# A change to a kernel

A Trainium2 kernel in raw Bass. Each change is traced through the code before it is run; then its result is given, and at the end why.

## The inputs

From the reference program:

~~~python
kernel_name = 'mk_decoder_postln_d1_seqx_r4_4f60dd'
~~~

The reference program's inputs, by name, type and shape:

~~~text
x: float32 [4, 512, 256]
ctx_1024: float32 [4, 512, 256]
L0_attn_q_w: float32 [256, 256]
L0_attn_k_w: float32 [256, 256]
L0_attn_v_w: float32 [256, 256]
L0_attn_b_w: float32 [4, 256]
L0_attn_convq_w: float32 [256, 4]
L0_attn_convk_w: float32 [256, 4]
L0_attn_convv_w: float32 [256, 4]
L0_attn_fir_s: float32 [4, 64, 3]
L0_attn_fir_l: float32 [4, 64, 31]
L0_attn_fir_wd: float32 [4, 64, 64]
L0_attn_g1_w: float32 [512, 316]
L0_attn_g1_b: float32 [512]
L0_attn_g2_w: float32 [20, 512]
L0_attn_g2_b: float32 [20]
L0_attn_value_bias: float32 [4]
L0_attn_log_temp: float32 [4]
L0_attn_floor_logit: float32 [4]
L0_attn_onorm_w: float32 [64]
L0_attn_o_w: float32 [256, 256]
L0_xattn_Wq: float32 [256, 256]
L0_xattn_bq: float32 [256]
L0_xattn_Wk: float32 [256, 256]
L0_xattn_bk: float32 [256]
L0_xattn_Wv: float32 [256, 256]
L0_xattn_bv: float32 [256]
L0_xattn_Wo: float32 [256, 256]
L0_xattn_bo: float32 [256]
L0_ffn_w_gate: int32 [768, 256]
L0_ffn_w_up: int32 [768, 256]
L0_ffn_w_down: int32 [256, 768]
~~~

## The kernel

This version passes the check below. Parts that the changes do not touch are left out, as marked.

~~~python
from contextlib import ExitStack
import numpy as np
import concourse.bass as bass
from concourse import mybir
F32 = mybir.dt.float32
I32 = mybir.dt.int32
F32R = mybir.dt.float32r
ALU = mybir.AluOpType
ACT = mybir.ActivationFunctionType
AX = mybir.AxisListType
P = 128
B, L, D = 4, 512, 256
H, DK = 4, 64
# ... lines 14 to 17 left out
CONV_K, FIR_S, FIR_L, FIR_W = 4, 3, 31, 64
# ... lines 19 to 31 left out
PADS = 15
def shape_constants():
    i = np.arange(P)
    c = {}
    c["ident"] = np.eye(P)
# ... lines 37 to 73 left out
class Signal:
    def __init__(self, sem, per_round, base=0):
        self.sem, self.n, self.base = sem, per_round, base
    def at(self, rnd, k):
        return rnd * self.n + (self.base + k)
    def two_before(self, rnd):
        return rnd * self.n + (self.base - self.n)
def carve(arena, sizes, at=0):
# ... lines 82 to 101 left out
    for t in range(TT):
        dve.wait_ge(sig[summed].sem, sig[summed].at(b, t // 2 + 1))
        v.bn_stats(buf["ln"][:, t, :], x[:, t, :]).then_inc(sig["ln_st"].sem, 1)
    dve.wait_ge(sig["ln_st"].sem, sig["ln_st"].at(b, TT))
    v.memset(scratch, 0.0)
    for t in range(TT):
        v.bn_aggr(buf["mv"][:, t, :], buf["ln"][:, t, :]).then_inc(sig["ln_st"].sem, 1)
    dve.wait_ge(sig["ln_st"].sem, sig["ln_st"].at(b, 2 * TT))
    v.tensor_scalar(buf["ve"], buf["mv"][:, :, 1], 1e-5, None, ALU.add).then_inc(sig["ln_st"].sem, 1)
def norm_apply(dve, b, x, buf, sig, dst, done):
    dve.wait_ge(sig["ln_rs"].sem, sig["ln_rs"].at(b, 1))
    for t in range(TT):
        dve.tensor_scalar(dst(t), x[:, t, :], buf["mv"][:, t, 0:1], buf["rs"][:, t:t + 1], ALU.subtract,
                          ALU.mult).then_inc(sig[done].sem, 1)
def layer(nc, dr, out):
    ctx = ExitStack()
    with ctx:
        def sb(name, shape, dt=F32):
            return ctx.enter_context(nc.sbuf_tensor(name, shape, dt))
        def signals(stage, names, free, pair=False):
            return {n: Signal(nc.alloc_semaphore(name=f"{n}_{stage}"), k, (k * pair + 1) if n in free else 0)
                    for n, k in names.items()}
        def give_back(*of):
            nc.clear_and_free_semaphores([x.sem for sig in of for x in sig])
        banks = ctx.enter_context(nc.psum_tensor("bank", [P, 8, 512], F32))
        bank = [banks[:, i, :] for i in range(8)]
        def next_at():
            return (nc.sbuf_base + 31) // 32 * 32
        def rounded(name, width, at):
            return nc.alloc_sbuf_tensor_at(name, [P, width], F32R, offset=at)[:, :]
        first_ctx_in = Signal(ctx.enter_context(nc.semaphore("first_ctx_in")), 0)
        first_ceo = Signal(ctx.enter_context(nc.semaphore("first_ceo")), 0)
        v_win_at = next_at()
        v_win = sb("v_win", [P, 2, BT, D])
        short = sb("short", [P, BT, D])
        delta = sb("delta", [P, BT, D])
        arena_at = next_at()
        arena = sb("arena", [P, 30624])
        const_shapes = {n: a.shape[1] for n, a in shape_constants().items() if n not in LATE_CONST}
        const = {n: sb("c_" + n, [P, w]) for n, w in const_shapes.items()}
        ident = const["ident"]
        levels = const["levels"][:, :].rearrange("p (k c) -> p k c", k=LEVELS - 1)
        late = carve(v_win[:, :, :, :].rearrange("p two t c -> p (two t c)"), {
            "dft": (2, 4 * P), "idft": (4, HALF), "xq_w": (KT, D), "xkv_w": (KT, 2 * D), "xo_w": (KT, D),
            "ffn_int": (2, KT * HID)})
        FFN_INT = 2 * 4 * P + 4 * HALF + KT * D + KT * 2 * D + KT * D
        late.update(carve(arena, {"not_dc": (2, XH), "is_dc": (2, XH), "dc_row": (1, P)}, at=30416))
        dft, idft, xq_w, xkv_w, xo_w = (late[n] for n in ("dft", "idft", "xq_w", "xkv_w", "xo_w"))
        not_dc, is_dc, dc_row = (late[n] for n in ("not_dc", "is_dc", "dc_row"))
        qkv_at = next_at()
        qkv_w = sb("qkv_w", [P, KT, 3 * D])
        ffn = [late["ffn_int"][:, 0, :], late["ffn_int"][:, 1, :], qkv_w[:, :, :].rearrange("p k n -> p (k n)")]
        first_ctx, ceo_0 = ffn[2][:, 2 * D:6 * D].rearrange("p (t c) -> p t c", t=TT), ffn[2][:, 0:4 * D]
        ffn_w = [rounded("w_gate", KT * HID, v_win_at + 4 * FFN_INT), rounded("w_up", KT * HID, v_win_at + 4 * (FFN_INT + KT * HID)),
                 rounded("w_down", KT * HID, qkv_at)]
        wg, wu = (w.rearrange("p (k n) -> p k n", k=KT) for w in ffn_w[0:2])
        wd = ffn_w[2].rearrange("p (k n) -> p k n", k=MF)
        stats = sb("stats", [P, BT, NG, 3, H])
        unused = sb("unused", [P, 2, DK])
        def stat_of(b, n, s):
            return stats[:, bass.ds(b * TT, TT), n, s, :]
        ffn_in = Signal(ctx.enter_context(nc.semaphore("ffn_in")), 0)
        ffn_ready = Signal(ctx.enter_context(nc.semaphore("ffn_ready")), 0)
        beta_w = sb("beta_w", [P, KT, COLS])
        conv_w = sb("conv_w", [P, 6, CONV_K])
        short_w = sb("short_w", [P, KT, FIR_S])
        g1x_w = carve(arena, {"g1x_w": (KT, GH)}, at=B * NJ * D)["g1x_w"]
        g1s_w = sb("g1s_w", [P, GH])
        g1_bias = sb("g1_bias", [P, GH // P])
        g2_w = sb("g2_w", [P, GH // P, COLS])
        onorm = sb("onorm", [P, 1])
        ow_w = sb("ow_w", [P, KT, D])
        xq_b = sb("xq_b", [P, D])
        xkv_b = sb("xkv_b", [P, 2 * D])
        xo_b = sb("xo_b", [P, D])
        g2_bias = sb("g2_bias", [P, NG * H])
        gate_par = sb("gate_par", [P, 3, H])
        inv_temp = sb("inv_temp", [P, H])
        inv_temp5 = sb("inv_temp5", [P, H, NG])
        floor = sb("floor", [P, H])
# ... lines 182 to 187 stand in the diff
        loaded = Signal(ctx.enter_context(nc.semaphore("loaded")), 0)
        ready = Signal(ctx.enter_context(nc.semaphore("ready")), 0)
        scratch = sb("scratch", [P, 1])[:]
        n_loads = [0]
        WL = B * NJ * D
        filtered = arena[:, 0:WL].rearrange("p (f t c) -> p f t c", f=2, c=D)
        SHORT, DELTA, PLAIN, WIDE, LONG = range(NG)
        TOEP = 2 * DK * PIECE
        toep = [arena[:, WL + i * TOEP:WL + (i + 1) * TOEP].rearrange("p (f c) -> p f c", c=PIECE) for i in range(TOEP_BUFS)]
        A2 = carve(arena, {
            "xT": (KT, L), "kq": (2, 4, L), "k_tok": (2, TT, D), "v_sc": (TT, D),
            "above": (TT, 2, KT, DK), "cross": (TT, 2, KT, DK), "atT": (TT, 2, KT, P), "X": (TT, 2, KT, DK),
            "XT": (TT, 2, P), "Z": (2, 2, 4, DK // 2), "full": (TT, 2, KT, P),
            "S": (2, KT, P), "ss": (32,), "ks": (16,), "C": (16,), "root": (TT, H), "rn": (2, 2 * TT, H), "th": (16,),
            "v_piece": (2, PIECE, B * NJ), "fir_s": (4, DK)},
            at=WL + TOEP_BUFS * TOEP)
        s2 = signals(2, {
            "xT_in": 16, "proj": 4, "tap_last": 4, "conv": 12, "silu": 4, "squares": 2, "beta_mm": 1, "beta_rows": 1, "beta_rows_out": 1, "ssq_mm": 1, "q_rows": 1, "q_rows_out": 1,
            "k_turned": 2, "k_out": 2, "beta_th": 1, "beta_out": 1, "ss_eps": 1, "norms": 2, "c_steps": 5,
            "k_scaled": 2, "k_back": 2, "kT_out": 2, "gram": 2, "cross_out": 2,
            "attn_mm": 2, "attn_out": 4, "v_scaled": 1, "z_mm": 10, "z_out": 10, "w_mm": 10, "x_out": 24,
            "x_turned": 10, "xt_out": 12, "end_mm": 6, "full_out": 6, "ks_mm": 3, "r_out": 3,
            "u_mm": 4, "u_out": 4, "s_mm": 3, "s_out": 3, "o_mm": 4, "o_out": 4, "squared": 0, "job_red": 0, "rows_sq": 0, "rows_red": 0, "corner": 0,
            "v_copied": 1, "fir_mm": 1, "windows_out": 1, "turn_mm": 1, "fir_out": 1}, ())
        toep_in = [ctx.enter_context(nc.semaphore(f"toep_in{i}")) for i in range(TOEP_BUFS)]
        heads = const["heads"][:, :].rearrange("p (m c) -> p m c", m=KT)
        by_token = lambda x: x.rearrange("p (t c) -> p t c", t=TT)
        def load_keys_xT(sp, b):
            sp.dma_start(A2["xT"], dr["xT"][b].rearrange("(k p) t -> p k t", p=P)).then_inc(s2["xT_in"].sem, 16)
        def load_toep(sp, piece):
            i = piece % TOEP_BUFS
            for f in range(2):
                src = dr[("toep_w", "toep_l")[f]][piece]
                src = bass.AP(src.tensor, src.offset, [[PIECE, P], [1, DK * PIECE]])
                sp.dma_start(toep[i][:, f * DK:(f + 1) * DK, :].rearrange("p f c -> p (f c)"), src).then_inc(toep_in[i], 16)
        at1 = WL + TOEP_BUFS * TOEP + KT * L
        A1 = [carve(arena, {"xT": (KT, L), "acc": (KT, L), "sh": (KT, L), "v_sq": (KT, L), "sh_sq": (KT, L), "rows": (P,)},
                    at=at1 + u * 5248) for u in range(2)]
        vT = [carve(arena, {"vT": (KT, DK + L)}, at=at1 + 2 * 5248 + b * KT * (DK + L))["vT"] for b in range(B)]
        s1 = signals(1, {
            "xT_in0": 16, "xT_in1": 16, "proj": 2, "tap_last": 2, "conv": 6, "silu": 2, "v_turned": 4, "sh_turned": 2,
            "v_out": 4, "sh_out": 2, "sh_conv": 6, "v_squared": 2, "sh_squared": 2, "sums": 1, "rows_out": 1, "rows_turned": 1,
            "sums_out": 1, "pads": 0}, ())
        def tap_one(nc, acc, src, m, j):
            return nc.vector.scalar_tensor_tensor(out=acc[:, j:L], in0=src[:, 0:L - j],
                                                  scalar=conv_w[:, m, CONV_K - 1 - j:CONV_K - j], in1=acc[:, j:L],
                                                  op0=ALU.mult, op1=ALU.add)
        v_bank, sums_bank = (lambda n: bank[n % 3]), bank[3]
        first_kq, key_bank = A2["kq"][:, 0, :, :], (lambda m: bank[m % 3])
        with nc.Block() as block:
            @block.sync
            def _(sp):
                def load_xT(b):
                    sp.dma_start(A1[b % 2]["xT"], dr["xT"][b].rearrange("(k p) t -> p k t", p=P))\
                        .then_inc(s1[f"xT_in{b % 2}"].sem, 16)
                def load(dst, src):
# ... lines 244 to 257 stand in the diff
                load(beta_w[:, :, 0:H], dr["b_wT"].rearrange("(k p) n -> p k n", p=P))
                load(g2_w[:, :, 0:NG * H], dr["g2_wT"].rearrange("(k p) n -> p k n", p=P))
                load(onorm[0:DK, :], dr["onorm"].rearrange("(p a) -> p a", a=1))
                load(onorm[DK:P, :], dr["onorm"].rearrange("(p a) -> p a", a=1))
                load(ow_w[:], dr["o_wT"].rearrange("(k p) n -> p k n", p=P))
                load(xq_b[0:1, :], dr["xq_b"].rearrange("(a n) -> a n", a=1))
                load(xkv_b[0:1, :], dr["xkv_b"].rearrange("(a n) -> a n", a=1))
# ... lines 265 to 273 stand in the diff
            @block.tensor
            def _(pe):
                turned_bank = lambda w: bank[4 + w % 2]
                def project(n):
                    b, m = n // KT, n % KT
                    if m == 0:
                        pe.wait_ge(s1[f"xT_in{b % 2}"].sem, s1[f"xT_in{b % 2}"].at(b // 2, 16))
                    if n >= 3:
                        pe.wait_ge(s1["conv"].sem, 3 * (n - 2))
                    for k in range(KT):
                        i = nc.tensor.matmul(v_bank(n)[:], qkv_w[:, k, (m + 4) * P:(m + 5) * P], A1[b % 2]["xT"][:, k, :],
                                             start=(k == 0), stop=(k == KT - 1))
                    i.then_inc(s1["proj"].sem, 1)
                def turn_v(b):
                    pe.wait_ge(s1["silu"].sem, s1["silu"].at(b, 2))
                    for w in range(4):
                        if b or w >= 2:
                            pe.wait_ge(s1["v_out"].sem, 4 * b + w - 1)
                        for j in range(2):
                            for k in range(KT):
                                c = (2 * w + j) * DK
                                i = nc.tensor.transpose(turned_bank(w)[:, j * D + k * P:j * D + (k + 1) * P],
                                                        vT[b][:, k, c:c + P], ident[:])
                        i.then_inc(s1["v_turned"].sem, 1)
                def turn_short(b):
                    pe.wait_ge(s1["sh_conv"].sem, s1["sh_conv"].at(b, 6))
                    for i2 in range(2):
                        if b:
                            pe.wait_ge(s1["sh_out"].sem, s1["sh_out"].at(b - 1, i2 + 1))
                        for t in range(2):
                            for k in range(KT):
                                i = nc.tensor.transpose(bank[6 + i2][:, t * D + k * P:t * D + (k + 1) * P],
                                                        A1[b % 2]["sh"][:, k, (2 * i2 + t) * P:(2 * i2 + t + 1) * P], ident[:])
                        i.then_inc(s1["sh_turned"].sem, 1)
                def head_sums(b):
                    if b == 0:
                        pe.wait_ge(loaded.sem, 16 * n_loads[0])
                    pe.wait_ge(s1["v_squared"].sem, s1["v_squared"].at(b, 2))
                    pe.wait_ge(s1["sh_squared"].sem, s1["sh_squared"].at(b, 2))
                    if b:
                        pe.wait_ge(s1["sums_out"].sem, s1["sums_out"].at(b - 1, 1))
                    a1 = A1[b % 2]
                    rows = (a1["sh"], a1["sh_sq"], vT[b][:, :, DK:], a1["v_sq"])
                    for j in range(4):
                        for m in range(KT):
                            for t in range(TT):
                                i = nc.tensor.matmul(sums_bank[COLS * t:COLS * (t + 1), 0:P], heads[:, m, 12 - 4 * j:12 - 4 * j + COLS],
                                                     rows[j][:, m, t * P:(t + 1) * P], start=(j == 0 and m == 0),
                                                     stop=(j == 3 and m == KT - 1))
                    i.then_inc(s1["sums"].sem, 1)
                def turn_sums(b):
                    pe.wait_ge(s1["rows_out"].sem, s1["rows_out"].at(b, 1))
                    nc.tensor.transpose(sums_bank[:, P:2 * P], A1[b % 2]["rows"], ident[:]).then_inc(s1["rows_turned"].sem, 1)
# ... lines 327 to 332 stand in the diff
                    for k in range(KT):
# ... lines 334 to 343 stand in the diff
                project(6)
                turn_short(0)
                head_sums(0)
                turn_short(1)
                project(7)
                turn_sums(0)
                head_sums(1)
                turn_v(2)
                turn_sums(1)
                project_keys(0)
                project_keys(1)
                turn_v(3)
                project_keys(2)
                turn_short(2)
                turn_short(3)
                project_keys(3)
# ... lines 360 to 366 stand in the diff
                        if b >= 2:
                            act.wait_ge(s1["silu"].sem, s1["silu"].at(b - 2, 2))
                        a(A1[b % 2]["acc"][:, m, :], v_bank(KT * b + m)[:], ACT.Copy, scale=conv_w[:, m + 4, CONV_K - 1:CONV_K])\
                            .then_inc(s1["tap_last"].sem, 1)
                def silus(b):
                    for m in range(KT):
                        act.wait_ge(s1["conv"].sem, s1["conv"].at(b, 3 * m + 3))
                        a(vT[b][:, m, DK:], A1[b % 2]["acc"][:, m, :], ACT.Silu).then_inc(s1["silu"].sem, 1)
                def v_squares(b):
                    for m in range(KT):
                        act.wait_ge(s1["silu"].sem, s1["silu"].at(b, m + 1))
                        a(A1[b % 2]["v_sq"][:, m, :], vT[b][:, m, DK:], ACT.Square).then_inc(s1["v_squared"].sem, 1)
                def short_squares(b):
                    for m in range(KT):
                        act.wait_ge(s1["sh_conv"].sem, s1["sh_conv"].at(b, 3 * m + 3))
                        a(A1[b % 2]["sh_sq"][:, m, :], A1[b % 2]["sh"][:, m, :], ACT.Square).then_inc(s1["sh_squared"].sem, 1)
                def v_out(b):
                    for w in range(4):
                        act.wait_ge(s1["v_turned"].sem, s1["v_turned"].at(b, w + 1))
                        nc.scalar.copy(v_win[:, :, b * TT + w, :],
                                       bank[4 + w % 2][:].rearrange("p (t c) -> p t c", t=2)).then_inc(s1["v_out"].sem, 1)
                def short_out(b):
                    for i2 in range(2):
                        act.wait_ge(s1["sh_turned"].sem, s1["sh_turned"].at(b, i2 + 1))
                        nc.scalar.copy(short[:, b * TT + 2 * i2:b * TT + 2 * i2 + 2, :],
                                       bank[6 + i2][:].rearrange("p (t c) -> p t c", t=2)).then_inc(s1["sh_out"].sem, 1)
                def rows_out(b):
                    act.wait_ge(s1["sums"].sem, s1["sums"].at(b, 1))
                    nc.scalar.copy(A1[b % 2]["rows"], sums_bank[:, 0:P]).then_inc(s1["rows_out"].sem, 1)
                def sums_out(b):
                    act.wait_ge(s1["rows_turned"].sem, s1["rows_turned"].at(b, 1))
                    nc.scalar.copy(stats[:, b * TT:(b + 1) * TT, SHORT:PLAIN + 1:2, 0:2, :].rearrange("p t n s h -> p t n (s h)"),
                                   by_token(sums_bank[:, P:2 * P])[:, :, 0:16].rearrange("p t (n c) -> p t n c", n=2))\
                        .then_inc(s1["sums_out"].sem, 1)
                def key_tap_last(m):
                    act.wait_ge(s2["proj"].sem, m + 1)
                    if m == 0:
                        act.wait_ge(s1["silu"].sem, s1["silu"].at(2, 2))
                    a(first_kq[:, m, :], key_bank(m)[:], ACT.Copy, scale=conv_w[:, m, CONV_K - 1:CONV_K]).then_inc(s2["tap_last"].sem, 1)
                def key_silu(m):
                    act.wait_ge(s2["conv"].sem, 3 * m + 3)
                    a(first_kq[:, m, :], first_kq[:, m, :], ACT.Silu).then_inc(s2["silu"].sem, 1)
                taps_last(0)
                taps_last(1)
                silus(0)
                v_out(0)
                silus(1)
                taps_last(2)
                v_out(1)
                v_squares(0)
                short_squares(0)
                short_out(0)
                v_squares(1)
                taps_last(3)
                rows_out(0)
                short_squares(1)
                sums_out(0)
                short_out(1)
                silus(2)
                silus(3)
                v_out(2)
                rows_out(1)
                key_tap_last(0)
                sums_out(1)
                key_tap_last(1)
                v_out(3)
                key_tap_last(2)
                short_out(2)
                key_silu(0)
                short_out(3)
                key_tap_last(3)
                key_silu(1)
                key_silu(2)
                key_silu(3)
# ... lines 441 to 447 stand in the diff
                        for j in range(1, CONV_K):
                            if j == 1:
                                dve.wait_ge(s1["tap_last"].sem, s1["tap_last"].at(b, m + 1))
                            else:
                                dve.wait_ge(s1["conv"].sem, s1["conv"].at(b, 3 * m + j - 1))
                            tap_one(nc, A1[b % 2]["acc"][:, m, :], v_bank(KT * b + m), m + 4, j).then_inc(s1["conv"].sem, 1)
                def short_conv(b):
                    dve.wait_ge(s1["silu"].sem, s1["silu"].at(b, 2))
                    if b >= 2:
                        dve.wait_ge(s1["sums"].sem, s1["sums"].at(b - 2, 1))
                    for k in range(KT):
                        for j in range(FIR_S):
                            src = vT[b][:, k, DK - j:DK - j + L]
                            w = short_w[:, k, FIR_S - 1 - j:FIR_S - j]
                            if j == 0:
                                v.tensor_scalar(A1[b % 2]["sh"][:, k, :], src, w, None, ALU.mult).then_inc(s1["sh_conv"].sem, 1)
                                continue
                            dve.wait_ge(s1["sh_conv"].sem, s1["sh_conv"].at(b, FIR_S * k + j))
                            v.scalar_tensor_tensor(out=A1[b % 2]["sh"][:, k, :], in0=src, scalar=w, in1=A1[b % 2]["sh"][:, k, :],
                                                   op0=ALU.mult, op1=ALU.add).then_inc(s1["sh_conv"].sem, 1)
# ... lines 468 to 473 stand in the diff
                    for j in range(1, CONV_K):
                        if j == 1:
                            dve.wait_ge(s2["tap_last"].sem, m + 1)
                        else:
                            dve.wait_ge(s2["conv"].sem, 3 * m + j - 1)
                        tap_one(nc, first_kq[:, m, :], key_bank(m), m, j).then_inc(s2["conv"].sem, 1)
            @block.gpsimd
            def _(pool):
                g = nc.gpsimd
                for b in range(B):
                    g.memset(vT[b][:, 0, 0:DK], 0.0).then_inc(s1["pads"].sem, 1)
                    g.memset(vT[b][:, 1, 0:DK], 0.0).then_inc(s1["pads"].sem, 1)
                g.memset(beta_w[:], 0.0).then_inc(s1["pads"].sem, 1)
                g.memset(g2_w[:], 0.0).then_inc(s1["pads"].sem, 1)
                g.memset(g1s_w[:], 0.0).then_inc(s1["pads"].sem, 1)
                g.memset(xq_b[:], 0.0).then_inc(s1["pads"].sem, 1)
                g.memset(xkv_b[:], 0.0).then_inc(s1["pads"].sem, 1)
                g.memset(half_exp[:, 0, :], -0.5).then_inc(s1["pads"].sem, 1)
                g.memset(half_exp[:, 1, :], 0.5).then_inc(s1["pads"].sem, 1)
        A3 = []
        for u in range(2):
            a3 = carve(arena, {
                "xT": (KT, L), "statT": (L,),
                "hdnT": (GH // P, L), "lgr": (P,), "lg": (TT, H, NG), "mx": (TT, H), "w": (TT, H, NG),
                "sq_b": (1024,), "x": (TT, D), "pv": (TT, D), "ps": (TT, D), "pd": (TT, D), "onT": (KT, L), "ssh": (TT * H,),
                "rh": (TT * H,), "ln": (TT, 6), "mv": (TT, 2), "ve": (TT,), "rs": (TT,), "nm": (TT,)}, at=B * NJ * D + KT * GH + u * 10600)
            a3["pwl"] = a3["hdnT"].rearrange("p k c -> p (k c)").rearrange("p (f t c) -> p f t c", t=TT, f=2)
            a3["on"], a3["xr"] = a3["pv"], a3["ps"]
            A3.append(a3)
        s3 = signals(3, {
            "xT3_in0": 16, "xT3_in1": 16, "x3_in0": 16, "x3_in1": 16, "last_sq": 0, "last_red": 0, "small": 0, "roots": 0, "st_zero": 0,
            "last_root": 0, "st_turned": 1, "st_out": 1, "hdn_mm": 4, "gelu": 4, "lg_mm": 1, "lg_rows": 1, "lg_rows_out": 1,
            "lg_pre": 4, "lg_exp": 1, "lg_post": 5, "p_wl": 3, "p_v": 1, "p_sd": 3, "o_sum": 3, "mix_sq": 2, "mix_ss": 4,
            "r_head": 2, "o_turned": 2, "o_norm": 2, "oT_out": 2, "y_mm": 2, "res": 2, "ln_st": 9, "ln_rs": 1, "nm_out": 1,
            "x1_out": 4}, ())
        def load_turned_rows(sp, b):
            sp.dma_start(A3[b % 2]["xT"], dr["xT"][b].rearrange("(k p) t -> p k t", p=P)).then_inc(s3[f"xT3_in{b % 2}"].sem, 16)
        def load_rows(sp, b):
            sp.dma_start(A3[b % 2]["x"], dr["x"][b].rearrange("(t p) d -> p t d", p=P)).then_inc(s3[f"x3_in{b % 2}"].sem, 16)
        hid_bank = lambda b, m: bank[2 + m % 2] if b else bank[m]
        flat_z = A2["Z"].rearrange("p h a n c -> p (h a n c)")
        A2["R"], A2["U"] = flat_z[:, 0:D], flat_z[:, D:2 * D]
        A2["sq"] = A2["XT"].rearrange("p t e c -> p (t e c)").rearrange("p (k c) -> p k c", k=KT)
        k_sq = A2["above"].rearrange("p t e k c -> p (t e k c)")
        kq_of = lambda b: A2["kq"][:, b % 2, :, :]
        kT_of, qT_of = (lambda b: kq_of(b)[:, 0:KT, :]), (lambda b: kq_of(b)[:, KT:2 * KT, :])
        tok_of = lambda b: A2["k_tok"][:, b % 2, :, :]
        norms_of = lambda b, a: A2["rn"][:, b % 2, a * TT:(a + 1) * TT, :]
        OPENING = 8
        FIRST_OF, LAST_LEVELS = (8, 14, 20, 29, NPIECE), range(25, 29)
        pieces_of = lambda b: range(FIRST_OF[b], LAST_LEVELS[0] if b == B - 2 else FIRST_OF[b + 1])
        fir_bank = lambda n: bank[4 + n % 2 if n < OPENING else 3]
        tok_bank = lambda n: bank[2 + n % 2 if n < OPENING else 3]
        FROM_ROWS = [(SHORT, 2), (PLAIN, 2), (SHORT, 3), (PLAIN, 3)]
        JOBS = [(WIDE, 0), (LONG, 0), (DELTA, 0), (WIDE, 1), (DELTA, 1), (LONG, 1),
                (DELTA, 2), (WIDE, 2), (LONG, 2), (WIDE, 3), (LONG, 3)]
        KS_BANK, S_BANK, O_BANK = 2, 4, 5
        zw_first = (4, 0)
        zw_bank = lambda th, i: bank[zw_first[th] + i]
        zw_pair = lambda th: banks[:, zw_first[th]:zw_first[th] + 2, 0:P]
        turn_bank = lambda th: bank[6 + th]
        gram_first = (6, 0)
        gram_bank = lambda th, e: bank[gram_first[th] + e]
        gram_pair = lambda th: banks[:, gram_first[th]:gram_first[th] + 2, :]
        proj_bank = lambda m: bank[2 + m % 2]
        half = lambda a: slice(a * DK, (a + 1) * DK)
        ident_half = lambda a: ident[half(a), half(a)]
        def branch(n, b):
            t = bass.ds(b * TT, TT)
            src = {SHORT: short[:, t, :], DELTA: delta[:, t, :], PLAIN: v_win[:, 1, t, :],
                   WIDE: filtered[:, 0, t, :], LONG: filtered[:, 1, t, :]}[n]
            return src.rearrange("p t (h c) -> p t h c", h=H)
        def rows_of_job(j):
            n, k = JOBS[j]
            return branch(n, k) if n == DELTA else filtered[:, n - WIDE, :, k * DK:(k + 1) * DK]
        def result_of_job(j, stat):
            n, k = JOBS[j]
            return stat_of(k, n, stat) if n == DELTA else stats[:, :, n, stat, k]
        def squares_of(j):
            if j == 6:
# ... lines 554 to 558 left out
            return x.rearrange("p (t h c) -> p t h c", t=TT, h=H) if JOBS[j][0] == DELTA else x.rearrange("p (t c) -> p t c", c=DK)
        def rows_squared(j):
            return delta[:, j * TT:(j + 1) * TT, :].rearrange("p t (h c) -> p t h c", h=H)
# ... lines 562 to 566 left out
        with nc.Block() as block:
            @block.sync
            def _(sp):
# ... lines 570 to 579 left out
                for b in range(B):
# ... lines 581 to 583 left out
                    if b == B - 1:
                        sp.wait_ge(s2["proj"].sem, s2["proj"].at(B - 1, 4))
                        sp.dma_start(first_ctx, dr["ctx"][0].rearrange("(t p) d -> p t d", p=P)).then_inc(first_ctx_in.sem, 16)
# ... lines 587 to 591 left out
                sp.dma_start(g1x_w, dr["g1x_wT"].rearrange("(k p) n -> p k n", p=P)).then_inc(g1x_in.sem, 16)
# ... lines 593 to 595 left out
                for n in ("dft", "idft"):
                    sp.dma_start(late[n].rearrange("p k f -> p (k f)"), dr["c_" + n]).then_inc(late_loaded.sem, 16)
                for n in ("xq_w", "xkv_w", "xo_w"):
                    sp.dma_start(late[n], dr[n + "T"].rearrange("(k p) n -> p k n", p=P)).then_inc(late_loaded.sem, 16)
            @block.tensor
            def _(pe):
# ... lines 602 to 606 left out
                def project(b, m):
# ... lines 608 to 613 left out
                    for k in range(KT):
                        i = mm(proj_bank(m)[:], qkv_w[:, k, m * P:(m + 1) * P], A2["xT"][:, k, :],
                               start=(k == 0), stop=(k == KT - 1))
                    i.then_inc(s2["proj"].sem, 1)
# ... lines 618 to 624 left out
                def turn_beta(b):
                    pe.wait_ge(s2["beta_rows_out"].sem, s2["beta_rows_out"].at(b, 1))
                    nc.tensor.transpose(bank[KS_BANK][:, P:2 * P], A2["R"][:, 0:P], ident[:]).then_inc(s2["beta_mm"].sem, 1)
# ... lines 628 to 654 left out
                def turn_k(b):
# ... lines 656 to 658 left out
                    for i2 in range(2):
                        for t in range(2):
                            for k in range(KT):
                                i = nc.tensor.transpose(turn_bank(i2)[:, t * D + k * P:t * D + (k + 1) * P],
                                                        kT_of(b)[:, k, (2 * i2 + t) * P:(2 * i2 + t + 1) * P], ident[:])
# ... lines 664 to 672 left out
                def turn_norms(b):
                    pe.wait_ge(s2["q_rows_out"].sem, s2["q_rows_out"].at(b, 1))
                    nc.tensor.transpose(turn_bank(0)[:, P:2 * P], A2["R"][:, P:2 * P], ident[:]).then_inc(s2["ssq_mm"].sem, 1)
                def turn_back(b, i2):
# ... lines 677 to 679 left out
                    for k in range(KT):
                        for t in range(2):
                            i = nc.tensor.transpose(bank[i2][:, (2 * k + t) * P:(2 * k + t + 1) * P],
                                                    tok_of(b)[:, 2 * i2 + t, k * P:(k + 1) * P], ident[:])
# ... lines 684 to 737 left out
                def turn_x(b, k, th):
# ... lines 739 to 744 left out
                    for t2 in range(2):
                        for e in range(2):
                            c = (2 * t2 + e) * P
                            i = nc.tensor.transpose(turn_bank(th)[:, c:c + P],
                                                    A2["X"][:, 2 * th + t2, e, :, :].rearrange("p k c -> p (k c)"), ident[:])
# ... lines 750 to 817 left out
                def updates(b, t, more):
# ... lines 819 to 827 left out
                    for h in range(H):
# ... lines 829 to 838 left out
                def outputs(b, t):
# ... lines 840 to 850 left out
                    for h in range(H):
                        for c in (0, DK):
                            i = mm(bank[O_BANK][c:c + DK, col + h * DK:col + (h + 1) * DK],
                                   A2["atT"][:, t, h % 2, h // 2, c:c + DK], A2["U"][:, h * DK:(h + 1) * DK],
                                   start=(t == 0 and h == 0), stop=(h == H - 1), skip_group_check=True)
# ... lines 856 to 932 left out
            def _(act):
                a = nc.scalar.activation
                def square(j):
# ... lines 936 to 938 left out
                    else:
                        act.wait_ge(s2["fir_out"].sem, (k + 1) * (NPIECE // H))
# ... lines 941 to 950 left out
                def tap_last(b, m):
                    act.wait_ge(s2["proj"].sem, s2["proj"].at(b, m + 1))
                    a(kq_of(b)[:, m, :], proj_bank(m)[:], ACT.Copy, scale=conv_w[:, m, CONV_K - 1:CONV_K])\
                        .then_inc(s2["tap_last"].sem, 1)
                def silu(b, m):
                    act.wait_ge(s2["conv"].sem, s2["conv"].at(b, 3 * m + 3))
                    a(kq_of(b)[:, m, :], kq_of(b)[:, m, :], ACT.Silu).then_inc(s2["silu"].sem, 1)
# ... lines 958 to 971 left out
                def beta_tanh(b):
                    act.wait_ge(s2["beta_mm"].sem, s2["beta_mm"].at(b, 1))
                    a(A2["th"].rearrange("p (t h) -> p t h", t=TT), by_token(bank[KS_BANK][:, P:2 * P])[:, :, 0:H], ACT.Tanh, scale=0.5).then_inc(s2["beta_th"].sem, 1)
                def gate_constants():
                    act.wait_ge(loaded.sem, 16 * n_loads[0])
                    a(inv_temp[:], gate_par[:, 1, :], ACT.Exp, scale=-1.0).then_inc(ready.sem, 1)
# ... lines 978 to 1085 left out
            def _(dve):
# ... lines 1087 to 1117 left out
                def q_sums(b):
                    dve.wait_ge(s2["ssq_mm"].sem, s2["ssq_mm"].at(b, 1))
                    v.tensor_scalar(A2["ss"][:, 0:16].rearrange("p (t h) -> p t h", t=TT), by_token(turn_bank(0)[:, P:2 * P])[:, :, 0:H], 1e-6, None,
                                    ALU.add).then_inc(s2["ss_eps"].sem, 1)
                def k_scale(b, i2):
                    dve.wait_ge(s2["norms"].sem, s2["norms"].at(b, 1))
                    kk = tok_of(b)[:, 2 * i2:2 * i2 + 2, :].rearrange("p t (h c) -> p (t h) c", h=H)
# ... lines 1125 to 1157 left out
                def job_rows(j):
# ... lines 1159 to 1161 left out
                    else:
                        dve.wait_ge(s2["fir_out"].sem, (k + 1) * (NPIECE // H))
# ... lines 1164 to 1218 left out
                def output_out(b, t):
# ... lines 1220 to 1226 left out
                    v.tensor_tensor(delta[:, b * TT + t, :].rearrange("p (h c) -> p h c", h=H),
                                    bank[O_BANK][:, col:col + D].rearrange("p (h c) -> p h c", h=H),
# ... lines 1229 to 1295 left out
            def _(pool):
# ... lines 1297 to 1303 left out
                def k_root(b):
                    pool.wait_ge(s2["c_steps"].sem, s2["c_steps"].at(b, 5))
                    g.tensor_tensor(A2["root"].rearrange("p t h -> p (t h)"), A2["C"], half_exp[:, 1, :], ALU.pow)\
                        .then_inc(s2["norms"].sem, 1)
                def q_roots(b):
# ... lines 1309 to 1312 left out
                    g.tensor_tensor(A2["rn"][:, b % 2, :, :].rearrange("p a h -> p (a h)"), A2["ss"],
                                    half_exp[:, :, :].rearrange("p a n -> p (a n)"), ALU.pow).then_inc(s2["norms"].sem, 1)
                def v_scale(b):
# ... lines 1316 to 1318 left out
                    g.tensor_tensor(A2["v_sc"].rearrange("p t (h c) -> p t h c", h=H),
                                    v_win[:, 1, bass.ds(b * TT, TT), :].rearrange("p t (h c) -> p t h c", h=H),
# ... lines 1321 to 1366 left out
        A4 = carve(arena, {"xeo": (2, TT * D), "ctx": (2, TT * D), "ceo": (2, TT * D)})
# ... lines 1368 to 1379 left out
        ctx_of = lambda b: A4["ctx"][:, b % 2, :].rearrange("p (t c) -> p t c", t=TT)
# ... lines 1381 to 1402 left out
        for u, (at, sg_at, h_at, xr_at, y_at, ln_at) in enumerate(((2048, 4608, 9216, 10240, 0, 5632),
                                                                  (6144, 11264, 12288, 17920, 24424, 25448))):
# ... lines 1405 to 1433 left out
        with nc.Block() as block:
            @block.sync
            def _(sp):
                def load_ctx(b):
                    if b >= 3:
                        sp.wait_ge(s4["ceo"].sem, s4["ceo"].at(b - 3, 2))
                    sp.dma_start(ctx_of(b), dr["ctx"][b].rearrange("(t p) d -> p t d", p=P))\
# ... lines 1441 to 1444 left out
                for n in ("not_dc", "is_dc", "dc_row"):
                    sp.dma_start(late[n].rearrange("p k f -> p (k f)"), dr["c_" + n]).then_inc(dc_loaded.sem, 16)
# ... lines 1447 to 1456 left out
                for w, (n, k) in zip(ffn, (("w_gateT", KT), ("w_upT", KT), ("w_downT", MF))):
                    if n == "w_downT":
                        sp.wait_ge(s4["spec_mm"].sem, spectrum(0, "c", 1) + 1)
                    sp.dma_start(w.bitcast(I32).rearrange("p (k n) -> p k n", k=k),
                                 dr[n].rearrange("(k p) n -> p k n", p=P)).then_inc(ffn_in.sem, 16)
# ... lines 1462 to 1468 left out
            def _(pe):
                mm = nc.tensor.matmul
                def statistics(b):
# ... lines 1472 to 1477 left out
                    for t in range(TT):
                        i = nc.tensor.transpose(bank[ST_BANK][0:60, t * P:(t + 1) * P],
                                                of_batch(b)[:, t, :, :, :].rearrange("p r s h -> p (r s h)"), ident[:])
# ... lines 1481 to 1504 left out
                def turn_logits(b):
                    pe.wait_ge(s3["lg_rows_out"].sem, s3["lg_rows_out"].at(b, 1))
                    nc.tensor.transpose(bank[LG_BANK][:, P:2 * P], A3[b % 2]["lgr"], ident[:]).then_inc(s3["lg_mm"].sem, 1)
                def turn_o(b):
# ... lines 1509 to 1511 left out
                    for k in range(KT):
                        for t in range(TT):
                            i = nc.tensor.transpose(turn3_bank(b, k)[:, t * P:(t + 1) * P], A3[b % 2]["on"][:, t, k * P:(k + 1) * P],
                                                    ident[:])
# ... lines 1516 to 1576 left out
                def turn_delays(p):
# ... lines 1578 to 1580 left out
                    for k in range(4):
                        i = mm(bank[TURN4_BANK][:, k * PW:(k + 1) * PW], A4["aeo"][rows_of(p), k * P:(k + 1) * P],
                               ident[rows_of(p), rows_of(p)], start=True, stop=True)
# ... lines 1584 to 1619 left out
                def turn(b):
# ... lines 1621 to 1627 left out
                    for k in range(KT):
                        for t in range(TT):
                            i = nc.tensor.transpose(x2_bank(b, k)[:, t * P:(t + 1) * P], short[:, b * TT + t, k * P:(k + 1) * P], ident[:])
# ... lines 1631 to 1738 left out
            def _(act):
# ... lines 1740 to 1827 left out
                a(A3[0]["sq_b"].rearrange("p (t h c) -> p t h c", t=TT, h=H), branch(DELTA, B - 1), ACT.Square).then_inc(s3["last_sq"].sem, 1)
# ... lines 1829 to 1893 left out
                for n, (b, m) in enumerate(steps):
# ... lines 1895 to 1898 left out
                    nc.scalar.activation(A5[u]["sg"][:, m % 2, :], gate_bank(n)[:], ACT.Silu, scale=1.0 / 127.0)\
# ... lines 1900 to 1909 left out
            def _(dve):
                v = nc.vector
                def gate_factors():
                    dve.wait_ge(loaded.sem, 16 * n_loads[0])
                    dve.wait_ge(ready.sem, 2)
                    v.tensor_copy(inv_temp5[:], over_last(inv_temp[:], NG)).then_inc(ready.sem, 1)
# ... lines 1916 to 1925 left out
                def last_delta():
# ... lines 1927 to 1930 left out
                    v.tensor_reduce(late_of(1), A3[0]["sq_b"].rearrange("p (t h c) -> p t h c", t=TT, h=H), AX.X, ALU.add)\
# ... lines 1932 to 1937 left out
                def softmax_before(b):
# ... lines 1939 to 1941 left out
                    v.tensor_tensor(flat(lg), by_token(bank[LG_BANK][:, P:2 * P])[:, :, 0:NG * H],
# ... lines 1943 to 1965 left out
                by_head = lambda x: x.rearrange("p t (h c) -> p t h c", h=H)
# ... lines 1967 to 2004 left out
                def head_norm(b):
                    u = b % 2
                    for i2 in range(2):
                        dve.wait_ge(s3["r_head"].sem, s3["r_head"].at(b, i2 + 1))
                        v.tensor_tensor(A3[u]["on"][:, 2 * i2:2 * i2 + 2, :].rearrange("p t (h c) -> p (t h) c", h=H),
# ... lines 2010 to 2267 left out
            def _(pool):
                g = nc.gpsimd
                give_back(s2.values())
                half_up = half_exp[:, 1, :].rearrange("p (t h) -> p t h", t=TT)
                def head_roots(b):
                    u = b % 2
                    for i2 in range(2):
                        part = slice(i2 * 8, i2 * 8 + 8)
                        pool.wait_ge(s3["mix_ss"].sem, s3["mix_ss"].at(b, 2 * i2 + 2))
                        g.tensor_tensor(A3[u]["rh"][:, part], A3[u]["ssh"][:, part], half_exp[:, 0, part], ALU.pow)\
                            .then_inc(s3["r_head"].sem, 1)
                def norm_roots(b):
                    u = b % 2
                    pool.wait_ge(s3["ln_st"].sem, s3["ln_st"].at(b, 9))
                    g.tensor_tensor(A3[u]["rs"], A3[u]["ve"], half_exp[:, 0, 0:TT], ALU.pow).then_inc(s3["ln_rs"].sem, 1)
# ... lines 2283 to 2292 left out
                def root(b):
                    pool.wait_ge(s4["ln_st"].sem, s4["ln_st"].at(b, 9))
                    g.tensor_tensor(A4["rs"][:, b, :], A4["ve"][:, b, :], half_exp[:, 0, 0:TT], ALU.pow).then_inc(s4["ln_rs"].sem, 1)
# ... lines 2296 to 2318 left out
                for b in range(B):
                    u = b % 2
                    pool.wait_ge(s5["ln_st"].sem, s5["ln_st"].at(b, 9))
                    nc.gpsimd.tensor_tensor(A5[u]["rs"], A5[u]["ve"], half_exp[:, 0, 0:TT], ALU.pow)\
                        .then_inc(s5["ln_rs"].sem, 1)
def kernel(**inputs):
# ... lines 2325 to 2337 left out
    arrays = {
        "x": a["x"], "xT": np.ascontiguousarray(a["x"].transpose(0, 2, 1)), "ctx": a["ctx_1024"],
        "qkv_wT": np.concatenate([turned(f"L0_attn_{n}_w") for n in "kqv"], axis=1),
        "b_wT": turned("L0_attn_b_w"),
        "conv_w": np.concatenate([a[f"L0_attn_conv{n}_w"] for n in "kqv"], axis=0),
# ... lines 2343 to 2357 left out
    dr = {n: nc.dram_tensor("in_" + n, v.shape, mybir.dt.from_np(v.dtype), kind="ExternalInput").ap()
          for n, v in arrays.items()}
    out = nc.dram_tensor("out_0", (B, L, D), F32, kind="ExternalOutput").ap()
    layer(nc, dr, out)
    r = _run(nc, [{"in_" + n: v for n, v in arrays.items()}], core_ids=[0])
    return r.results[0]["out_0"]
~~~

## The check

Each version is built for the chip and then run in the instruction-level simulator with its race detector on. The run must end, and the outputs must be finite and agree with the reference within bounds. A version can fail by a data race, a semaphore race, a deadlock, NaN or inf, wrong values, a read of memory that it has not written, or a refusal by the build. The simulator fills memory that was never written with NaN and refuses most reads of bytes that still belong to an earlier tile.

## Change 1, to the kernel above

~~~diff
--- before.py
+++ after.py
@@ -182,6 +182,8 @@
         keep = sb("keep", [P, H])
         half_exp = sb("half_exp", [P, 2, 16])
         first_loaded = Signal(ctx.enter_context(nc.semaphore("first_loaded")), 0)
+        v_w_in = Signal(ctx.enter_context(nc.semaphore("v_w_in")), 0)
+        taps_in = Signal(ctx.enter_context(nc.semaphore("taps_in")), 0)
         dc_loaded = Signal(ctx.enter_context(nc.semaphore("dc_loaded")), 0)
         late_loaded = Signal(ctx.enter_context(nc.semaphore("late_loaded")), 0)
         g1x_in = Signal(ctx.enter_context(nc.semaphore("g1x_in")), 0)
@@ -244,14 +246,16 @@
                     sp.dma_start(dst, src).then_inc(loaded.sem, 16)
                     n_loads[0] += 1
                 load_xT(0)
-                sp.dma_start(qkv_w[:], dr["qkv_wT"].rearrange("(k p) n -> p k n", p=P)).then_inc(first_loaded.sem, 16)
-                sp.dma_start(conv_w[:], dr["conv_w"].rearrange("(m p) j -> p m j", p=P)).then_inc(first_loaded.sem, 16)
+                sp.dma_start(conv_w[:], dr["conv_w"].rearrange("(m p) j -> p m j", p=P)).then_inc(taps_in.sem, 16)
+                load_xT(1)
+                sp.dma_start(ident[:], dr["c_ident"]).then_inc(first_loaded.sem, 16)
                 sp.dma_start(short_w[:], dr["fir_s"].rearrange("(k p) j -> p k j", p=P)).then_inc(first_loaded.sem, 16)
-                sp.dma_start(ident[:], dr["c_ident"]).then_inc(first_loaded.sem, 16)
-                load_xT(1)
                 for n in const:
                     if n != "ident":
                         load(const[n][:], dr["c_" + n])
+                sp.wait_ge(s1["proj"].sem, s1["proj"].at(0, 2))
+                load_xT(2)
+                sp.dma_start(qkv_w[:, :, 0:2 * D], dr["qkv_wT"].rearrange("(k p) n -> p k n", p=P)[:, :, 0:2 * D]).then_inc(first_loaded.sem, 16)
                 sp.wait_ge(s1["pads"].sem, PADS)
                 load(g1s_w[0:60, :], dr["g1s_wT"])
                 load(g1_bias[:], dr["g1_b"])
@@ -265,9 +269,8 @@
                 load(xo_b[:], dr["xo_b"].partition_broadcast(P))
                 load(g2_bias[:], dr["g2_b"].partition_broadcast(P))
                 load(gate_par[:, :, :].rearrange("p a h -> p (a h)"), dr["gate_par"].partition_broadcast(P))
-                for b in range(2, B):
-                    sp.wait_ge(s1["proj"].sem, s1["proj"].at(b - 2, 2))
-                    load_xT(b)
+                sp.wait_ge(s1["proj"].sem, s1["proj"].at(1, 2))
+                load_xT(3)
                 load_keys_xT(sp, 0)
                 for n in range(TOEP_BUFS):
                     load_toep(sp, n)
@@ -327,6 +330,7 @@
                 def project_keys(m):
                     if m == 0:
                         pe.wait_ge(s2["xT_in"].sem, 16)
+                        pe.wait_ge(first_loaded.sem, 16 * 3)
                         pe.wait_ge(s1["conv"].sem, s1["conv"].at(B - 1, 6))
                     elif m == 3:
                         pe.wait_ge(s2["conv"].sem, 3)
@@ -334,10 +338,11 @@
                         i = nc.tensor.matmul(key_bank(m)[:], qkv_w[:, k, m * P:(m + 1) * P], A2["xT"][:, k, :],
                                              start=(k == 0), stop=(k == KT - 1))
                     i.then_inc(s2["proj"].sem, 1)
-                pe.wait_ge(first_loaded.sem, 16 * 4)
-                pe.wait_ge(s1["pads"].sem, PADS)
+                pe.wait_ge(v_w_in.sem, 16)
                 for n in range(5):
                     project(n)
+                pe.wait_ge(first_loaded.sem, 16 * 2)
+                pe.wait_ge(s1["pads"].sem, PADS)
                 turn_v(0)
                 project(5)
                 turn_v(1)
@@ -360,7 +365,10 @@
             @block.scalar
             def _(act):
                 a = nc.scalar.activation
-                act.wait_ge(first_loaded.sem, 16 * 4)
+                act.dma_start(qkv_w[:, :, 2 * D:3 * D], dr["qkv_wT"].rearrange("(k p) n -> p k n", p=P)[:, :, 2 * D:3 * D]).then_inc(v_w_in.sem, 16)
+                act.wait_ge(s1["pads"].sem, PADS)
+                a(inv_temp[:], half_exp[:, 0, 0:H], ACT.Silu)
+                act.wait_ge(taps_in.sem, 16)
                 def taps_last(b):
                     for m in range(KT):
                         act.wait_ge(s1["proj"].sem, s1["proj"].at(b, m + 1))
@@ -441,7 +449,7 @@
             @block.vector
             def _(dve):
                 v = nc.vector
-                dve.wait_ge(first_loaded.sem, 16 * 4)
+                dve.wait_ge(taps_in.sem, 16)
                 dve.wait_ge(s1["pads"].sem, PADS)
                 def conv(b):
                     for m in range(KT):
@@ -468,6 +476,8 @@
                 for b in (0, 2):
                     conv(b)
                     conv(b + 1)
+                    if b == 0:
+                        dve.wait_ge(first_loaded.sem, 16 * 2)
                     short_conv(b)
                     short_conv(b + 1)
                 for m in range(4):
~~~

### Trace

1. Inventory, hunk by hunk.
 - Hunk 1 adds semaphores `v_w_in` and `taps_in`.
 - Hunk 2 (SP) moves `conv_w` to `taps_in`. `first_loaded` now carries `ident`, then `short_w`, then, after a wait on `proj` and `load_xT(2)`, columns 0:512 of `qkv_w`.
 - Hunk 3 (SP) replaces the loop over b = 2, 3 by a wait at(1, 2) and `load_xT(3)`.
 - Hunk 4 (PE) adds `first_loaded` >= 48 in `project_keys(0)`.
 - Hunk 5 (PE) starts on `v_w_in` >= 16. After five projections it waits `first_loaded` >= 32 and `PADS`.
 - Hunk 6 (ACT) issues the DMA of `qkv_w` columns 512:768, waits `PADS`, runs a Silu into `inv_temp`, then waits `taps_in`.
 - Hunk 7 (DVE) waits `taps_in` >= 16 in place of `first_loaded` >= 64.
 - Hunk 8 (DVE) waits `first_loaded` >= 32 before `short_conv(0)`.

2. Value weights. Does every column `project` reads come from the ACT DMA? `project` reads `qkv_w[:, k, (m + 4) * P:(m + 5) * P]`. That is 512:640 for m = 0 and 640:768 for m = 1. The ACT DMA writes 2*D = 512 to 3*D = 768. PE waits `v_w_in` >= 16, and that DMA is the only increment of the semaphore, so 16 means all landed. The SP part writes 0:512, bytes disjoint from these reads. Closed by `pe.wait_ge(v_w_in.sem, 16)`.

3. Key weights. `project_keys(m)` for m = 0..3 reads columns 0:512. It waits `first_loaded` >= 48, the full total of three DMAs at 16 each (`ident`, `short_w`, key part). A full total cannot be met while any of the three is short. The later calls m = 1..3 follow on the same queue, behind that wait.

4. xT slots. `load_xT(2)` overwrites `A1[0]["xT"]`, last read by project(0) and project(1). SP waits `proj` at(0, 2) = 2, and those two matmul groups give 1 each. `load_xT(3)` overwrites `A1[1]["xT"]`, read by project(2) and project(3); the wait is at(1, 2) = 4. On the semaphores, `xT_in0` gets 16 from batch 0 and 16 more from batch 2. The second is issued only after `proj` = 2, hence after PE saw 16. `xT_in1` works alike. Both waits have a single set of increments that can meet them.

5. Deadlock. SP now stops at `proj` >= 2 before issuing the loads that follow. What does project(0) need? `v_w_in` from ACT's first instruction, and `load_xT(0)`, which is SP's first. Project(1) needs nothing more. Project(3) waits `conv` >= 3; DVE's first conv needs `taps_in` (SP's second DMA), `PADS`, and `tap_last` from ACT. ACT needs `PADS` and `taps_in`.
 Pool makes the pads without any wait: 4*2 + 5 + 2 = 15 = `PADS`. Project(4) waits `xT_in0` >= 32, from `load_xT(2)`, issued after `proj` = 2. It also waits `conv` >= 6. `head_sums(0)` waits `loaded`, whose DMAs wait only for `proj` >= 2 and `PADS`. No cycle is visible.

6. The ACT Silu. `a(inv_temp[:], half_exp[:, 0, 0:H], ACT.Silu)` reads `half_exp[:, 0, :]`, memset to -0.5 by Pool, ordered by ACT's `PADS` wait. The shapes are [128, 4] to [128, 4], SBUF to SBUF, legal on ScalarE. `inv_temp` is rewritten by `gate_constants` in the next block on the same engine, an Exp of `gate_par`, so the Silu value is not what later code is meant to use. Whether two writes on one engine across a block end are ordered further is not visible; no read falls between them in the printed lines.

7. Other readers of moved data. `conv_w` is read by ACT in `taps_last` and DVE in `tap_one`. Both wait `taps_in` >= 16, a semaphore with one DMA. The key taps come later on the same engines. `vT` pad columns are read by `turn_v` after PE's `PADS` wait and by `short_conv` after DVE's. `heads` is covered by the full count of `loaded`.

8. `ident` and `short_w`. Does `first_loaded` >= 32 prove that both have landed? PE runs `pe.wait_ge(first_loaded.sem, 16 * 2)` before `turn_v(0)` transposes with `ident`; DVE runs the same wait before `short_conv(0)` reads `short_w`. The semaphore has three contributors. The third is the key-weight DMA, `qkv_w[:, :, 0:2 * D]`. If it can be in flight before 32 is reached by the first two, its engine increments can fill the count.

9. What holds the third back? Before it SP has `sp.wait_ge(s1["proj"].sem, s1["proj"].at(0, 2))`. The producers of `proj` 1 and 2 are project(0) and project(1). These wait only `v_w_in` >= 16 and `xT_in0` >= 16. Neither depends on `ident` or `short_w`: PE's `first_loaded` wait comes after project(4), and DVE's after conv(1). So nothing makes `ident` and `short_w` complete before the third DMA is issued.

10. Can queue order serve instead? All three are issued from SP. The Trainium skill's page "DMA: Bandwidth & Descriptors" says completion is not FIFO per issuing engine. It also says that when DMAs in flight share a semaphore, a partial wait can pass on the later one's early increments; on HWDGE the sequencer even writes 16 − k at once. Numbers: `ident` gives 16, `short_w` stands at 10 of 16, the key part gives 6 early ones; the sum is 32 and `short_w` has not landed. Two unordered sets of increments can meet the same wait.

11. Timing does not remove it. PE reaches its wait after project(4), which needs `load_xT(2)`, issued just before the third DMA, to land. So the third DMA is normally already issued when PE waits. In practice the small earlier loads have probably landed by then, so values would likely come out right, but for DVE's wait the ordering is missing on every schedule. The old code waited 64 of 64, a full total, and had no such partial wait on `first_loaded`.

12. Does a plain data race come ahead of it? The unordered read of `short_w` follows from the same hole, but through the semaphore. The remaining buffers (`qkv_w` parts, xT slots, `conv_w`) are ordered by steps 2 to 7.

13. Weighing. The one fault is the wait for 32 on a semaphore to which a third, unordered DMA adds. Detection as a semaphore race is expected, at the PE or DVE wait. A wrong value or data race would be only a possible consequence. The doubt left is whether the detector takes DMAs of one queue as finishing in order. The forecast is a semaphore race on `first_loaded`.

Verdict before the run: it fails with a semaphore race (chance of passing: 20 in 100).

### Result

The version failed with a semaphore race.

~~~text
SemaphoreRace: DVE (I-495) waits for semaphore $104 first_loaded >= 32, which can be met by SP (I-58) (incremented it to 16), SP (I-59) (incremented it to 32) and also by SP (I-59) (incremented it to 32), SP (I-70) (incremented it to 48): on hardware the wait may pass after either.
~~~

## Trying a fix

Steps 8 to 10 found this fault: I-58, I-59 and I-70 are the SP loads of `ident`, `short_w` and the key columns, and I-495 is DVE's wait for 32 before `short_conv(0)`. The key columns must leave `first_loaded`; `loaded` suits, since its printed waits, `head_sums(0)`'s included, take the full total.

~~~diff
--- before.py
+++ after.py
@@ -256,5 +256,5 @@
                 sp.wait_ge(s1["proj"].sem, s1["proj"].at(0, 2))
                 load_xT(2)
-                sp.dma_start(qkv_w[:, :, 0:2 * D], dr["qkv_wT"].rearrange("(k p) n -> p k n", p=P)[:, :, 0:2 * D]).then_inc(first_loaded.sem, 16)
+                load(qkv_w[:, :, 0:2 * D], dr["qkv_wT"].rearrange("(k p) n -> p k n", p=P)[:, :, 0:2 * D])
                 sp.wait_ge(s1["pads"].sem, PADS)
                 load(g1s_w[0:60, :], dr["g1s_wT"])
@@ -331,5 +331,4 @@
                     if m == 0:
                         pe.wait_ge(s2["xT_in"].sem, 16)
-                        pe.wait_ge(first_loaded.sem, 16 * 3)
                         pe.wait_ge(s1["conv"].sem, s1["conv"].at(B - 1, 6))
                     elif m == 3:
~~~

`first_loaded` now totals 32, so both waits for 32 take every increment. `load` raises `n_loads[0]`, and PE's wait for that total in `head_sums(0)` stands ahead of `project_keys(0)`, so the key columns are still covered. The load waits only for `proj` 2, which needs no `loaded`, so no cycle arises. No semaphore or space is added. The risks left are a partial wait on `loaded` in a left-out line and a second fault that the first one hid. Chance of passing: 87 in 100.

The patched version passed the check.

The run confirms that the reported race is gone and that the check finds no second fault behind it; the patched version was not run on a chip. The patch cures the fault: both waits for 32 take the full total of `first_loaded`. It adds a little ordering: `head_sums(0)`, which does not read the key columns, now waits for them too.

## Why change 1 failed

A wait on a semaphore shared by several DMAs proves that the DMAs it counts have landed only if every increment that it does not count is ordered after the wait, or after the increments that it counts. Here the key columns' increments were ordered after neither. The skill page on DMA, which step 10 cites, gives the rule behind this. Before the change the waits on `first_loaded` asked for the total of its four DMAs, so no increment was left uncounted. A chip could read stale `short_w`; that was not run.

The trace in hindsight. Steps 8 to 10 decided it, and they hold. Step 11's "the ordering is missing on every schedule" holds too, as a statement about ordering.

The message settles step 13's doubt: the detector does not take DMAs from SP as finishing in order. It names the DVE wait, and the patched version closes the hole there. Step 6 left the order of the two `inv_temp` writes open; the patched version keeps that Silu and passes. Step 11's guess that values would likely come out right was not tested.

To carry over. When loads are split or moved among DMAs on one semaphore, check for each wait that every DMA it does not count is ordered after the wait or after the completion of those it counts. A later DMA held back only by an unrelated wait is ordered after neither.
